# A change to a kernel

A Trainium2 kernel in raw Bass. Each change is traced through the code before it is run; then its result is given, and at the end why.

## The inputs

From the reference program:

~~~python
kernel_name = 'mk_cond_seq_d1_seqx_r2_a484a7'
~~~

The reference program's inputs, by name, type and shape:

~~~text
x: float32 [16, 512, 512]
itok_B_0_2: int32 [16]
L0_cond_w1_nr: float32 [512, 512]
L0_cond_b1_nr: float32 [512]
L0_cond_w2_nr: float32 [512, 512]
L0_cond_b2_nr: float32 [512]
L0_cond_w1_tsr: float32 [512, 512]
L0_cond_b1_tsr: float32 [512]
L0_cond_w2_tsr: float32 [512, 512]
L0_cond_b2_tsr: float32 [512]
L0_cond_w1_sr: float32 [512, 1024]
L0_cond_b1_sr: float32 [1024]
L0_cond_w2_sr: float32 [1024, 512]
L0_cond_b2_sr: float32 [512]
L0_cond_w3_sr: float32 [512, 512]
L0_cond_b3_sr: float32 [512]
L0_cond_gamma: float32 [512]
L0_cond_beta: float32 [512]
~~~

## The kernel

This version passes the check below.

~~~python
from contextlib import ExitStack
import concourse.bass as bass
from concourse import mybir
P = 128
NBATCH = 16
T = 512
H = 512
HC = H // P
TT = T // P
EPS = 1e-5
NR, TSR, SR, NONE = 0, 1, 2, 3
W1, W2, W3 = {NR: 0, SR: 8, TSR: 28}, {NR: 4, SR: 16, TSR: 32}, {SR: 24}
N_WCHUNK = 36
B1, B2 = {NR: 0, TSR: 4, SR: 8}, {SR: 16}
N_BCOL = 20
R_GAMMA, R_BETA, N_ROW = 3, 4, 5
ITEMS = [("x", 0), ("w", 0), ("x", 1)] + [("w", u) for u in range(1, N_WCHUNK // 2)]
SLOTS = [0, 1, 2, 3, 4, 0, 1, 2, 3, 4] + [0, 1, 2] * 3 + [0]
N_ITEM = len(ITEMS)
Y_ITEMS = 10
NEEDS = {NR: ITEMS.index(("w", 3)) + 1, SR: ITEMS.index(("w", 13)) + 1, TSR: N_ITEM, NONE: N_ITEM}
WOVEN = {NR: (1, 2, 2, 3, 3), SR: (0, 1, 1, 1), TSR: (), NONE: ()}
def item_before(i):
    before = [n for n in range(i) if SLOTS[n] == SLOTS[i]]
    return before[-1] if before else None
def conditional_mlp(nc, x, x_t, cond, weights, bias_cols, rows, out):
    fp32, fp32r, i32 = mybir.dt.float32, mybir.dt.float32r, mybir.dt.int32
    ALU, ACT = mybir.AluOpType, mybir.ActivationFunctionType
    ctx = ExitStack()
    with ctx:
        def sb(name, shape, dt=fp32):
            return ctx.enter_context(nc.sbuf_tensor(name, shape, dt))
        def sem(name):
            return ctx.enter_context(nc.semaphore(name))
        w_hi = sb("w_hi", [P, N_WCHUNK, H], fp32r)
        w_lo = sb("w_lo", [P, N_WCHUNK, H], fp32r)
        stage = sb("stage", [P, 3, 2, T])
        x_hi = sb("x_hi", [P, HC, T], fp32r)
        x_lo = sb("x_lo", [P, HC, T], fp32r)
        g_hi = sb("g_hi", [P, 4, T], fp32r)
        g_lo = sb("g_lo", [P, 4, T], fp32r)
        y = sb("y", [P, TT, H])
        row = sb("row", [P, N_ROW, H])
        bcol = sb("bcol", [P, N_BCOL])
        cond_sb = sb("cond_sb", [1, NBATCH], i32)
        bn = sb("bn", [P, TT, 6])
        mv = sb("mv", [P, TT, 2])
        var_eps = sb("var_eps", [P, TT])
        rstd = sb("rstd", [P, TT])
        power = sb("power", [P, TT])
        bank = [ctx.enter_context(nc.psum_tensor(f"bank{i}", [P, 512], fp32)) for i in range(8)]
        g_hi32 = g_hi[:, :, :].bitcast(fp32)
        x_hi32 = x_hi[:, :, :].bitcast(fp32)
        w_hi32 = w_hi[:, :, :].bitcast(fp32)
        s_const = sem("s_const")
        s_power = sem("s_power")
        s_full = [sem(f"s_full{i}") for i in range(5)]
        s_hi = sem("s_hi")
        s_item = sem("s_item")
        s_xs = sem("s_xs")
        s_stage = sem("s_stage")
        s_h = sem("s_h")
        s_g = sem("s_g")
        s_gs = sem("s_gs")
        s_y = sem("s_y")
        s_acc = sem("s_acc")
        s_row = [sem(f"s_row{t}") for t in range(TT)]
        s_xb = sem("s_xb")
        s_ev = sem("s_ev")
        s_bn = sem("s_bn")
        s_mv = sem("s_mv")
        s_var = sem("s_var")
        s_eps = sem("s_eps")
        s_rstd = sem("s_rstd")
        s_rstd_end = sem("s_rstd_end")
        s_v = sem("s_v")
        s_v_end = sem("s_v_end")
        s_n = sem("s_n")
        s_fin = sem("s_fin")
        s_out = [sem(f"s_out{t}") for t in range(TT)]
        def take(eng, s, n=1):
            eng.wait_ge(s, n)
            eng.sem_inc(s, -n)
        def dispatch(eng, b, body):
            c = eng.value_load(cond_sb[0:1, bass.ds(b, 1)])
            with eng.If(c == NR):
                body(NR)
            with eng.Else():
                with eng.If(c == SR):
                    body(SR)
                with eng.Else():
                    with eng.If(c == TSR):
                        body(TSR)
                    with eng.Else():
                        body(NONE)
        def over_batches(eng, step):
            step(0, True, False)
            with eng.Fori(1, NBATCH - 1) as b:
                step(b, False, False)
            step(NBATCH - 1, False, True)
        def slot(s):
            return stage[:, s, :, :] if s < 3 else y[:, 2 * (s - 3):2 * (s - 3) + 2, :]
        def n_hidden(kind):
            return {NR: 4, TSR: 4, SR: 8, NONE: 0}[kind]
        def hidden_bank(kind, j):
            if kind != SR:
                return j
            return (3, 2)[j] if j < 2 else 4 + (j - 2) % 4
        def first_items(kind, split):
            left = iter(range(NEEDS[NR], N_ITEM))
            for _ in range(NEEDS[kind] - NEEDS[NR]):
                split(next(left))
            def behind(j):
                for n in range(WOVEN[kind][j] if j < len(WOVEN[kind]) else 0):
                    split(next(left))
                if j == n_hidden(kind):
                    for i in left:
                        split(i)
            return behind
        block = ctx.enter_context(nc.Block())
        @block.sync
        def _(eng):
            x_rows = x.rearrange("b (p c) h -> b p c h", c=TT)
            out_rows = out.rearrange("b (p c) h -> b p c h", c=TT)
            x_halves = x_t.rearrange("b f p n -> (b f) p n")
            def load_slot(s, src):
                eng.dma_start(slot(s), src.rearrange("p (c n) -> p c n", c=2)).then_inc(s_full[s], 16)
            def tile_of(dram, b, t):
                return dram[bass.ds(b, 1), :, t, :].rearrange("a p h -> p (a h)")
            def store(b, t):
                take(eng, s_fin)
                eng.dma_start(tile_of(out_rows, b, t), y[:, t, :]).then_inc(s_out[t], 16)
            def load_row(b, t):
                eng.dma_start(y[:, t, :], tile_of(x_rows, b, t)).then_inc(s_row[t], 16)
            for i, (what, n) in enumerate(ITEMS):
                if item_before(i) is not None:
                    eng.wait_ge(s_item, item_before(i) + 1)
                load_slot(SLOTS[i], x_halves[n] if what == "x" else weights[n])
                if i == 4:
                    eng.dma_start(cond_sb[:, :], cond.rearrange("(a b) -> a b", a=1)).then_inc(s_const, 16)
                    eng.dma_start(bcol[:, :], bias_cols).then_inc(s_const, 16)
                    eng.dma_start(row[:, :, :], rows.rearrange("(a r) h -> a r h", a=1).to_broadcast([P, N_ROW, H])).then_inc(s_const, 16)
                if i == Y_ITEMS + 3:
                    eng.wait_ge(s_item, Y_ITEMS)
                    for t in range(TT):
                        load_row(0, t)
            for f in range(2):
                eng.wait_ge(s_item, max(n for n in range(N_ITEM) if SLOTS[n] == f) + 1)
                load_slot(f, x_halves[2 + f])
            def step(b, last=False):
                if not last:
                    for f in range(2):
                        take(eng, s_stage)
                        load_slot(f, x_halves[bass.ds(b * 2 + (2 + f), 1), :, :].rearrange("a p n -> p (a n)"))
                def reload(t):
                    take(eng, s_out[t], 16)
                    load_row(b, t)
                for t in range(TT):
                    store(b - 1, t)
                    if t >= 2:
                        reload(t - 2)
                reload(2)
                reload(3)
            with eng.Fori(1, NBATCH - 1) as b:
                step(b)
            step(NBATCH - 1, True)
            for t in range(TT):
                store(NBATCH - 1, t)
            for t in range(TT):
                take(eng, s_out[t], 16)
        @block.tensor
        def _(eng):
            def product(dst, a_hi, a_lo, b_hi, b_lo, first, final):
                eng.matmul(dst, a_hi, b_hi, start=first, stop=False)
                eng.matmul(dst, a_hi, b_lo, start=False, stop=False)
                return eng.matmul(dst, a_lo, b_hi, start=False, stop=final)
            def layer1(kind, j, staged=False):
                dst, n = bank[hidden_bank(kind, j)][:, :], bass.ts(j % HC, P)
                wide = 2 if kind == SR else 1
                for c in range(HC):
                    if staged and c % 2 == 0:
                        eng.wait_ge(s_item, 2 + c)
                    w = W1[kind] + wide * c + j // HC
                    last = product(dst, w_hi[:, w, n], w_lo[:, w, n], x_hi[:, c, :], x_lo[:, c, :], c == 0, c == HC - 1)
                last.then_inc(s_h, 1)
            def layer2_sr(j, i):
                w, n = W2[SR] + j, bass.ts(i, P)
                return product(bank[i][:, :], w_hi[:, w, n], w_lo[:, w, n], g_hi[:, j % 4, :], g_lo[:, j % 4, :], j == 0, j == 7)
            def last_layer(w, claim):
                def add(j, t):
                    n = bass.ts(t, P)
                    return product(bank[4 + t][:, :], g_hi[:, j, n], g_lo[:, j, n], w_hi[:, w + j, :], w_lo[:, w + j, :], j == 0, j == HC - 1)
                for j in range(2):
                    take(eng, s_gs)
                    for t in range(TT):
                        if claim and j == 0:
                            take(eng, s_acc)
                        add(j, t)
                take(eng, s_gs, 2)
                for t in range(TT):
                    add(2, t)
                    add(3, t).then_inc(s_y, 1)
            def step(b, first, last):
                def body(kind):
                    if not first:
                        for f in range(2):
                            take(eng, s_xs)
                            eng.sem_inc(s_stage, 1)
                    if kind == NONE:
                        return
                    if not (first and kind == NR):
                        eng.wait_ge(s_item, NEEDS[kind])
                    if kind != SR:
                        for j in range(HC):
                            layer1(kind, j, staged=first and kind == NR and j == 0)
                        if first and kind == NR:
                            eng.wait_ge(s_item, NEEDS[NR])
                        last_layer(W2[kind], claim=True)
                        return
                    for j in range(4):
                        if j == 2:
                            take(eng, s_acc, 4)
                        layer1(kind, j)
                    for j in range(6):
                        if j != 1:
                            take(eng, s_gs)
                        for i in range(HC):
                            if j == 0 and i == 2:
                                take(eng, s_gs)
                            layer2_sr(j, i)
                        if j + 4 < 8:
                            layer1(kind, j + 4)
                    take(eng, s_gs, 2)
                    for i in range(HC):
                        layer2_sr(6, i)
                        layer2_sr(7, i).then_inc(s_h, 1)
                    last_layer(W3[SR], claim=False)
                dispatch(eng, b, body)
            eng.wait_ge(s_const, 48)
            eng.sem_inc(s_acc, 4)
            over_batches(eng, step)
        @block.scalar
        def _(eng):
            def hi_slot(s, dst):
                take(eng, s_full[s], 16)
                eng.copy(dst, slot(s)).then_inc(s_hi, 1)
            def split_item(i):
                what, n = ITEMS[i]
                hi_slot(SLOTS[i], (x_hi if what == "x" else w_hi)[:, 2 * n:2 * n + 2, :])
            def gelu(psum, slot, col, landed=1):
                if landed:
                    take(eng, s_h, landed)
                b = bcol[:, col:col + 1]
                eng.activation(g_hi[:, slot, :], psum, ACT.Gelu, bias=b)
                eng.activation(psum, psum, ACT.Gelu, bias=b).then_inc(s_g, 1)
            def step(b, first, last):
                def body(kind):
                    behind = first_items(kind, split_item) if first else None
                    for j in range(n_hidden(kind)):
                        gelu(bank[hidden_bank(kind, j)][:, :], j % 4, B1[kind] + j)
                        if first:
                            behind(j)
                    if first:
                        behind(n_hidden(kind))
                    if not last:
                        for f in range(2):
                            hi_slot(f, x_hi[:, 2 * f:2 * f + 2, :])
                    if kind == SR:
                        for i in range(HC):
                            gelu(bank[i][:, :], i, B2[SR] + i, (1, 1, 2, 0)[i])
                    if last:
                        return
                    for t in range(TT):
                        take(eng, s_v)
                        take(eng, s_rstd)
                        eng.activation(y[:, t, :], y[:, t, :], ACT.Copy, scale=rstd[:, t:t + 1]).then_inc(s_n, 1)
                dispatch(eng, b, body)
            for i in range(NEEDS[NR]):
                split_item(i)
            eng.wait_ge(s_const, 48)
            over_batches(eng, step)
        @block.vector
        def _(eng):
            def lo_slot(s, lo, hi32, c):
                take(eng, s_hi)
                return eng.tensor_tensor(lo[:, c, :], slot(s), hi32[:, c, :], ALU.subtract)
            def split_item(i):
                what, n = ITEMS[i]
                lo, hi32 = (x_lo, x_hi32) if what == "x" else (w_lo, w_hi32)
                lo_slot(SLOTS[i], lo, hi32, slice(2 * n, 2 * n + 2)).then_inc(s_item, 1)
            def lo_chunk(psum, slot):
                take(eng, s_g)
                eng.tensor_tensor(g_lo[:, slot, :], psum, g_hi32[:, slot, :], ALU.subtract).then_inc(s_gs, 1)
            def residual(kind, t):
                take(eng, s_xb)
                if kind != NONE:
                    take(eng, s_y)
                    eng.tensor_tensor(y[:, t, :], bank[4 + t][:, :], y[:, t, :], ALU.add).then_inc(s_ev, 1)
            def stats(kind, t):
                if kind != NONE:
                    take(eng, s_ev)
                    eng.sem_inc(s_acc, 1)
                eng.bn_stats(bn[:, t, :], y[:, t, :]).then_inc(s_bn, 1)
            def moments(kind, t):
                take(eng, s_bn)
                eng.bn_aggr(mv[:, t, :], bn[:, t, :]).then_inc(s_mv, 1)
            def centre(kind, t, done):
                take(eng, s_mv)
                eng.sem_inc(s_var, 1)
                eng.scalar_tensor_tensor(out=y[:, t, :], in0=y[:, t, :], scalar=mv[:, t, 0:1], in1=row[:, R_GAMMA, :],
                                         op0=ALU.subtract, op1=ALU.mult).then_inc(done, 1)
            def finish(t):
                take(eng, s_v_end)
                take(eng, s_rstd_end)
                eng.scalar_tensor_tensor(out=y[:, t, :], in0=y[:, t, :], scalar=rstd[:, t:t + 1], in1=row[:, R_BETA, :],
                                         op0=ALU.mult, op1=ALU.add).then_inc(s_fin, 1)
            def step(b, first, last):
                def body(kind):
                    behind = first_items(kind, split_item) if first else None
                    for j in range(n_hidden(kind)):
                        lo_chunk(bank[hidden_bank(kind, j)][:, :], j % 4)
                        if first:
                            behind(j)
                    if first:
                        behind(n_hidden(kind))
                    if not last:
                        for f in range(2):
                            lo_slot(f, x_lo, x_hi32, slice(2 * f, 2 * f + 2)).then_inc(s_xs, 1)
                    if kind == SR:
                        for i in range(HC):
                            lo_chunk(bank[i][:, :], i)
                    if last:
                        for t in range(TT + 1):
                            if t < TT:
                                residual(kind, t)
                            if t > 0:
                                finish_later = t - 1
                                centre(kind, finish_later, s_v_end)
                            if t < TT:
                                stats(kind, t)
                                moments(kind, t)
                            if t > 0:
                                finish(t - 1)
                        return
                    for t in range(0, TT, 2):
                        residual(kind, t)
                        residual(kind, t + 1)
                        stats(kind, t)
                        stats(kind, t + 1)
                        moments(kind, t)
                        moments(kind, t + 1)
                        centre(kind, t, s_v)
                        centre(kind, t + 1, s_v)
                dispatch(eng, b, body)
            for i in range(NEEDS[NR]):
                split_item(i)
            eng.wait_ge(s_const, 48)
            over_batches(eng, step)
        @block.gpsimd
        def _(eng):
            eng.memset(power[:, :], -0.5).then_inc(s_power, 1)
            eng.wait_ge(s_power, 1)
            eng.wait_ge(s_const, 48)
            def step(b, first, last):
                def body(kind):
                    for t in range(TT):
                        take(eng, s_row[t], 16)
                        if kind == NONE:
                            eng.sem_inc(s_xb, 1)
                        else:
                            eng.tensor_tensor(y[:, t, :], y[:, t, :], row[:, kind, :], ALU.add).then_inc(s_xb, 1)
                dispatch(eng, b, body)
                n = 1 if last else 2
                for t in range(0, TT, n):
                    take(eng, s_var, n)
                    eng.tensor_scalar(var_eps[:, t:t + n], mv[:, t:t + n, 1], EPS, None, ALU.add).then_inc(s_eps, 1)
                    take(eng, s_eps)
                    eng.tensor_tensor(rstd[:, t:t + n], var_eps[:, t:t + n], power[:, t:t + n], ALU.pow).then_inc(
                        s_rstd_end if last else s_rstd, n)
                if not last:
                    for t in range(TT):
                        take(eng, s_n)
                        eng.tensor_tensor(y[:, t, :], y[:, t, :], row[:, R_BETA, :], ALU.add).then_inc(s_fin, 1)
            over_batches(eng, step)
def kernel(x, itok_B_0_2, L0_cond_w1_nr, L0_cond_b1_nr, L0_cond_w2_nr, L0_cond_b2_nr, L0_cond_w1_tsr, L0_cond_b1_tsr,
           L0_cond_w2_tsr, L0_cond_b2_tsr, L0_cond_w1_sr, L0_cond_b1_sr, L0_cond_w2_sr, L0_cond_b2_sr, L0_cond_w3_sr,
           L0_cond_b3_sr, L0_cond_gamma, L0_cond_beta):
    import numpy as np
    import concourse.bacc as bacc
    from concourse.bass_utils import run_bass_kernel_spmd
    x = np.ascontiguousarray(x)
    def by_column(w):
        h, n = w.shape
        return np.asarray(w).reshape(P, HC, n // H, H).transpose(1, 2, 0, 3).reshape(-1, P, H)
    def by_chunk(w):
        return np.asarray(w).reshape(-1, P, H)
    chunks = np.concatenate([
        by_column(L0_cond_w1_nr), by_chunk(L0_cond_w2_nr), by_column(L0_cond_w1_sr), by_chunk(L0_cond_w2_sr),
        by_chunk(L0_cond_w3_sr), by_column(L0_cond_w1_tsr), by_chunk(L0_cond_w2_tsr)])
    arrays = {
        "x": x,
        "x_t": np.ascontiguousarray(
            x.reshape(NBATCH, P, TT, P, HC).transpose(0, 4, 3, 2, 1).reshape(NBATCH, 2, 2, P, T).transpose(0, 1, 3, 2, 4)
        ).reshape(NBATCH, 2, P, 2 * T),
        "cond": np.ascontiguousarray(itok_B_0_2),
        "weights": np.ascontiguousarray(chunks.reshape(N_WCHUNK // 2, 2, P, H).transpose(0, 2, 1, 3)).reshape(-1, P, 2 * H),
        "bias_cols": np.ascontiguousarray(np.concatenate([
            np.asarray(L0_cond_b1_nr), np.asarray(L0_cond_b1_tsr), np.asarray(L0_cond_b1_sr), np.asarray(L0_cond_b2_sr)]).reshape(N_BCOL, P).T),
        "rows": np.stack([np.asarray(a) for a in (L0_cond_b2_nr, L0_cond_b2_tsr, L0_cond_b3_sr, L0_cond_gamma, L0_cond_beta)]),
    }
    nc = bacc.Bacc("TRN2", target_bir_lowering=False, num_devices=1)
    args = [nc.dram_tensor(n, a.shape, mybir.dt.from_np(a.dtype), kind="ExternalInput").ap() for n, a in arrays.items()]
    out = nc.dram_tensor("out", x.shape, mybir.dt.float32, kind="ExternalOutput").ap()
    conditional_mlp(nc, *args, out)
    result = run_bass_kernel_spmd(nc, [arrays], core_ids=[0])
    return result.results[0]["out"]
~~~

## The check

Each version is built for the chip and then run in the instruction-level simulator with its race detector on. The run must end, and the outputs must be finite and agree with the reference within bounds. A version can fail by a data race, a semaphore race, a deadlock, NaN or inf, wrong values, a read of memory that it has not written, or a refusal by the build. The simulator fills memory that was never written with NaN and refuses most reads of bytes that still belong to an earlier tile.

## Change 1, to the kernel above

~~~diff
--- before.py
+++ after.py
@@ -14,15 +14,22 @@
 B1, B2 = {NR: 0, TSR: 4, SR: 8}, {SR: 16}
 N_BCOL = 20
 R_GAMMA, R_BETA, N_ROW = 3, 4, 5
-ITEMS = [("x", 0), ("w", 0), ("x", 1)] + [("w", u) for u in range(1, N_WCHUNK // 2)]
-SLOTS = [0, 1, 2, 3, 4, 0, 1, 2, 3, 4] + [0, 1, 2] * 3 + [0]
-N_ITEM = len(ITEMS)
-Y_ITEMS = 10
-NEEDS = {NR: ITEMS.index(("w", 3)) + 1, SR: ITEMS.index(("w", 13)) + 1, TSR: N_ITEM, NONE: N_ITEM}
-WOVEN = {NR: (1, 2, 2, 3, 3), SR: (0, 1, 1, 1), TSR: (), NONE: ()}
-def item_before(i):
-    before = [n for n in range(i) if SLOTS[n] == SLOTS[i]]
-    return before[-1] if before else None
+PAIRS = {"nr": 0, "sr": 4, "tsr": 14}
+EARLY = [("x0", 0), ("nr", 0), ("x0", 1), ("nr", 1), ("nr", 2), ("nr", 3),
+         ("sr", 0), ("sr", 1), ("sr", 2), ("sr", 3)]
+EARLY_SLOTS = [0, 1, 2, 3, 4, 0, 1, 2, 3, 4]
+N_PROLOGUE = 6
+SR_REST = [("sr", n) for n in range(4, 10)]
+X1, TSR_ALL = [("x1", 0), ("x1", 1)], [("tsr", n) for n in range(4)]
+def late_loads(kind):
+    if kind == NR:
+        return list(zip(X1 + SR_REST + TSR_ALL, [0, 1] + [2, 0, 1, 2, 0, 1] + [2, 0, 1, 2]))
+    return list(zip(SR_REST + TSR_ALL + X1, [2, 0, 1, 2, 0, 1] + [2, 0, 1, 2] + [0, 1]))
+def late_splits(kind):
+    rest = EARLY[N_PROLOGUE:]
+    if kind == NR:
+        return rest[:1], [rest[1:3], rest[3:], [], []], SR_REST[4:]
+    return rest + SR_REST, [[]] * 8, []
 def conditional_mlp(nc, x, x_t, cond, weights, bias_cols, rows, out):
     fp32, fp32r, i32 = mybir.dt.float32, mybir.dt.float32r, mybir.dt.int32
     ALU, ACT = mybir.AluOpType, mybir.ActivationFunctionType
@@ -53,10 +60,13 @@
         x_hi32 = x_hi[:, :, :].bitcast(fp32)
         w_hi32 = w_hi[:, :, :].bitcast(fp32)
         s_const = sem("s_const")
+        s_cond = sem("s_cond")
+        s_bias = sem("s_bias")
+        s_affine = sem("s_affine")
         s_power = sem("s_power")
         s_full = [sem(f"s_full{i}") for i in range(5)]
         s_hi = sem("s_hi")
-        s_item = sem("s_item")
+        s_split = {g: sem(f"s_split_{g}") for g in ("x0", "x1", "nr", "sr", "tsr")}
         s_xs = sem("s_xs")
         s_stage = sem("s_stage")
         s_h = sem("s_h")
@@ -70,7 +80,7 @@
         s_bn = sem("s_bn")
         s_mv = sem("s_mv")
         s_var = sem("s_var")
-        s_eps = sem("s_eps")
+        s_own = sem("s_own")
         s_rstd = sem("s_rstd")
         s_rstd_end = sem("s_rstd_end")
         s_v = sem("s_v")
@@ -106,23 +116,23 @@
             if kind != SR:
                 return j
             return (3, 2)[j] if j < 2 else 4 + (j - 2) % 4
-        def first_items(kind, split):
-            left = iter(range(NEEDS[NR], N_ITEM))
-            for _ in range(NEEDS[kind] - NEEDS[NR]):
-                split(next(left))
-            def behind(j):
-                for n in range(WOVEN[kind][j] if j < len(WOVEN[kind]) else 0):
-                    split(next(left))
-                if j == n_hidden(kind):
-                    for i in left:
-                        split(i)
-            return behind
+        def operand(item):
+            group, n = item
+            if group in PAIRS:
+                n += PAIRS[group]
+            c = slice(2 * n, 2 * n + 2)
+            if group in PAIRS:
+                return w_hi[:, c, :], w_lo[:, c, :], w_hi32[:, c, :]
+            return x_hi[:, c, :], x_lo[:, c, :], x_hi32[:, c, :]
+        def slot_of(kind):
+            return {**dict(zip(EARLY, EARLY_SLOTS)), **dict(late_loads(kind))}
         block = ctx.enter_context(nc.Block())
         @block.sync
         def _(eng):
             x_rows = x.rearrange("b (p c) h -> b p c h", c=TT)
             out_rows = out.rearrange("b (p c) h -> b p c h", c=TT)
             x_halves = x_t.rearrange("b f p n -> (b f) p n")
+            eng.dma_start(cond_sb[:, :], cond.rearrange("(a b) -> a b", a=1)).then_inc(s_cond, 16)
             def load_slot(s, src):
                 eng.dma_start(slot(s), src.rearrange("p (c n) -> p c n", c=2)).then_inc(s_full[s], 16)
             def tile_of(dram, b, t):
@@ -132,21 +142,37 @@
                 eng.dma_start(tile_of(out_rows, b, t), y[:, t, :]).then_inc(s_out[t], 16)
             def load_row(b, t):
                 eng.dma_start(y[:, t, :], tile_of(x_rows, b, t)).then_inc(s_row[t], 16)
-            for i, (what, n) in enumerate(ITEMS):
-                if item_before(i) is not None:
-                    eng.wait_ge(s_item, item_before(i) + 1)
-                load_slot(SLOTS[i], x_halves[n] if what == "x" else weights[n])
-                if i == 4:
-                    eng.dma_start(cond_sb[:, :], cond.rearrange("(a b) -> a b", a=1)).then_inc(s_const, 16)
+            def load_item(item, s, former):
+                group, n = item
+                if former:
+                    eng.wait_ge(s_split[former[0]], former[1] + 1)
+                load_slot(s, weights[PAIRS[group] + n] if group in PAIRS else x_halves[n + (2 if group == "x1" else 0)])
+            def load_broadcast(first, end, s):
+                eng.dma_start(row[:, first:end, :], rows.rearrange("(a r) h -> a r h", a=1)[:, first:end, :].to_broadcast(
+                    [P, end - first, H])).then_inc(s, 16)
+            in_slot = {}
+            for i, (item, s) in enumerate(zip(EARLY, EARLY_SLOTS)):
+                load_item(item, s, in_slot.get(s))
+                in_slot[s] = item
+                if i == 2:
                     eng.dma_start(bcol[:, :], bias_cols).then_inc(s_const, 16)
-                    eng.dma_start(row[:, :, :], rows.rearrange("(a r) h -> a r h", a=1).to_broadcast([P, N_ROW, H])).then_inc(s_const, 16)
-                if i == Y_ITEMS + 3:
-                    eng.wait_ge(s_item, Y_ITEMS)
-                    for t in range(TT):
-                        load_row(0, t)
-            for f in range(2):
-                eng.wait_ge(s_item, max(n for n in range(N_ITEM) if SLOTS[n] == f) + 1)
-                load_slot(f, x_halves[2 + f])
+            def body(kind):
+                held = dict(in_slot)
+                for i, (item, s) in enumerate(late_loads(kind)):
+                    if i == 2:
+                        load_broadcast(0, R_GAMMA, s_bias)
+                        for t in range(TT):
+                            if t % 2 == 0:
+                                y_item = in_slot[3 + t // 2]
+                                eng.wait_ge(s_split[y_item[0]], y_item[1] + 1)
+                            load_row(0, t)
+                    if i == 4:
+                        load_broadcast(R_GAMMA, N_ROW, s_affine)
+                    load_item(item, s, held[s])
+                    held[s] = item
+                for f in range(2):
+                    eng.wait_ge(s_split[held[f][0]], held[f][1] + 1)
+            dispatch(eng, 0, body)
             def step(b, last=False):
                 if not last:
                     for f in range(2):
@@ -179,7 +205,8 @@
                 wide = 2 if kind == SR else 1
                 for c in range(HC):
                     if staged and c % 2 == 0:
-                        eng.wait_ge(s_item, 2 + c)
+                        eng.wait_ge(s_split["x0"], c // 2 + 1)
+                        eng.wait_ge(s_split["nr"], c // 2 + 1)
                     w = W1[kind] + wide * c + j // HC
                     last = product(dst, w_hi[:, w, n], w_lo[:, w, n], x_hi[:, c, :], x_lo[:, c, :], c == 0, c == HC - 1)
                 last.then_inc(s_h, 1)
@@ -208,19 +235,24 @@
                             eng.sem_inc(s_stage, 1)
                     if kind == NONE:
                         return
-                    if not (first and kind == NR):
-                        eng.wait_ge(s_item, NEEDS[kind])
+                    if kind == SR:
+                        eng.wait_ge(s_split["sr"], 4)
+                    if kind == TSR:
+                        eng.wait_ge(s_split["tsr"], 4)
+                    if first and kind != NR:
+                        eng.wait_ge(s_split["x0"], 2)
                     if kind != SR:
                         for j in range(HC):
                             layer1(kind, j, staged=first and kind == NR and j == 0)
-                        if first and kind == NR:
-                            eng.wait_ge(s_item, NEEDS[NR])
+                        if kind == NR:
+                            eng.wait_ge(s_split["nr"], 4)
                         last_layer(W2[kind], claim=True)
                         return
                     for j in range(4):
                         if j == 2:
                             take(eng, s_acc, 4)
                         layer1(kind, j)
+                    eng.wait_ge(s_split["sr"], 8)
                     for j in range(6):
                         if j != 1:
                             take(eng, s_gs)
@@ -234,9 +266,10 @@
                     for i in range(HC):
                         layer2_sr(6, i)
                         layer2_sr(7, i).then_inc(s_h, 1)
+                    eng.wait_ge(s_split["sr"], 10)
                     last_layer(W3[SR], claim=False)
                 dispatch(eng, b, body)
-            eng.wait_ge(s_const, 48)
+            eng.wait_ge(s_cond, 16)
             eng.sem_inc(s_acc, 4)
             over_batches(eng, step)
         @block.scalar
@@ -244,9 +277,8 @@
             def hi_slot(s, dst):
                 take(eng, s_full[s], 16)
                 eng.copy(dst, slot(s)).then_inc(s_hi, 1)
-            def split_item(i):
-                what, n = ITEMS[i]
-                hi_slot(SLOTS[i], (x_hi if what == "x" else w_hi)[:, 2 * n:2 * n + 2, :])
+            def split_item(item, s):
+                hi_slot(s, operand(item)[0])
             def gelu(psum, slot, col, landed=1):
                 if landed:
                     take(eng, s_h, landed)
@@ -255,14 +287,20 @@
                 eng.activation(psum, psum, ACT.Gelu, bias=b).then_inc(s_g, 1)
             def step(b, first, last):
                 def body(kind):
-                    behind = first_items(kind, split_item) if first else None
+                    before, behind, final = late_splits(kind) if first else ([], [[]] * 8, [])
+                    slots = slot_of(kind)
+                    for item in before:
+                        split_item(item, slots[item])
                     for j in range(n_hidden(kind)):
                         gelu(bank[hidden_bank(kind, j)][:, :], j % 4, B1[kind] + j)
-                        if first:
-                            behind(j)
+                        for item in behind[j]:
+                            split_item(item, slots[item])
                     if first:
-                        behind(n_hidden(kind))
-                    if not last:
+                        for item in X1:
+                            split_item(item, slots[item])
+                        for item in SR_REST[:4] if kind == NR else []:
+                            split_item(item, slots[item])
+                    elif not last:
                         for f in range(2):
                             hi_slot(f, x_hi[:, 2 * f:2 * f + 2, :])
                     if kind == SR:
@@ -274,20 +312,22 @@
                         take(eng, s_v)
                         take(eng, s_rstd)
                         eng.activation(y[:, t, :], y[:, t, :], ACT.Copy, scale=rstd[:, t:t + 1]).then_inc(s_n, 1)
+                    for item in final:
+                        split_item(item, slots[item])
                 dispatch(eng, b, body)
-            for i in range(NEEDS[NR]):
-                split_item(i)
-            eng.wait_ge(s_const, 48)
+            for item, s in zip(EARLY[:N_PROLOGUE], EARLY_SLOTS):
+                split_item(item, s)
+            eng.wait_ge(s_const, 16)
+            eng.wait_ge(s_cond, 16)
             over_batches(eng, step)
         @block.vector
         def _(eng):
-            def lo_slot(s, lo, hi32, c):
+            def lo_slot(s, lo, hi32):
                 take(eng, s_hi)
-                return eng.tensor_tensor(lo[:, c, :], slot(s), hi32[:, c, :], ALU.subtract)
-            def split_item(i):
-                what, n = ITEMS[i]
-                lo, hi32 = (x_lo, x_hi32) if what == "x" else (w_lo, w_hi32)
-                lo_slot(SLOTS[i], lo, hi32, slice(2 * n, 2 * n + 2)).then_inc(s_item, 1)
+                return eng.tensor_tensor(lo, slot(s), hi32, ALU.subtract)
+            def split_item(item, s):
+                _, lo, hi32 = operand(item)
+                lo_slot(s, lo, hi32).then_inc(s_split[item[0]], 1)
             def lo_chunk(psum, slot):
                 take(eng, s_g)
                 eng.tensor_tensor(g_lo[:, slot, :], psum, g_hi32[:, slot, :], ALU.subtract).then_inc(s_gs, 1)
@@ -316,16 +356,26 @@
                                          op0=ALU.mult, op1=ALU.add).then_inc(s_fin, 1)
             def step(b, first, last):
                 def body(kind):
-                    behind = first_items(kind, split_item) if first else None
+                    before, behind, final = late_splits(kind) if first else ([], [[]] * 8, [])
+                    slots = slot_of(kind)
+                    for item in before:
+                        split_item(item, slots[item])
                     for j in range(n_hidden(kind)):
                         lo_chunk(bank[hidden_bank(kind, j)][:, :], j % 4)
-                        if first:
-                            behind(j)
+                        for item in behind[j]:
+                            split_item(item, slots[item])
                     if first:
-                        behind(n_hidden(kind))
-                    if not last:
+                        for item in X1:
+                            split_item(item, slots[item])
+                        eng.wait_ge(s_split["x1"], 2)
+                        eng.sem_inc(s_xs, 2)
+                        for item in SR_REST[:4] if kind == NR else []:
+                            split_item(item, slots[item])
+                        eng.wait_ge(s_affine, 16)
+                    elif not last:
                         for f in range(2):
-                            lo_slot(f, x_lo, x_hi32, slice(2 * f, 2 * f + 2)).then_inc(s_xs, 1)
+                            c = slice(2 * f, 2 * f + 2)
+                            lo_slot(f, x_lo[:, c, :], x_hi32[:, c, :]).then_inc(s_xs, 1)
                     if kind == SR:
                         for i in range(HC):
                             lo_chunk(bank[i][:, :], i)
@@ -351,36 +401,50 @@
                         moments(kind, t + 1)
                         centre(kind, t, s_v)
                         centre(kind, t + 1, s_v)
+                    for item in final:
+                        split_item(item, slots[item])
                 dispatch(eng, b, body)
-            for i in range(NEEDS[NR]):
-                split_item(i)
-            eng.wait_ge(s_const, 48)
+            for item, s in zip(EARLY[:N_PROLOGUE], EARLY_SLOTS):
+                split_item(item, s)
+            eng.wait_ge(s_cond, 16)
             over_batches(eng, step)
         @block.gpsimd
         def _(eng):
             eng.memset(power[:, :], -0.5).then_inc(s_power, 1)
             eng.wait_ge(s_power, 1)
-            eng.wait_ge(s_const, 48)
+            eng.wait_ge(s_cond, 16)
+            eng.wait_ge(s_bias, 16)
             def step(b, first, last):
                 def body(kind):
+                    def split_tsr():
+                        for item in TSR_ALL:
+                            hi, lo, hi32 = operand(item)
+                            s = slot_of(kind)[item]
+                            take(eng, s_full[s], 16)
+                            eng.tensor_copy(hi, slot(s)).then_inc(s_own, 1)
+                            take(eng, s_own)
+                            eng.tensor_tensor(lo, slot(s), hi32, ALU.subtract).then_inc(s_split["tsr"], 1)
                     for t in range(TT):
                         take(eng, s_row[t], 16)
                         if kind == NONE:
                             eng.sem_inc(s_xb, 1)
                         else:
                             eng.tensor_tensor(y[:, t, :], y[:, t, :], row[:, kind, :], ALU.add).then_inc(s_xb, 1)
-                dispatch(eng, b, body)
-                n = 1 if last else 2
-                for t in range(0, TT, n):
-                    take(eng, s_var, n)
-                    eng.tensor_scalar(var_eps[:, t:t + n], mv[:, t:t + n, 1], EPS, None, ALU.add).then_inc(s_eps, 1)
-                    take(eng, s_eps)
-                    eng.tensor_tensor(rstd[:, t:t + n], var_eps[:, t:t + n], power[:, t:t + n], ALU.pow).then_inc(
-                        s_rstd_end if last else s_rstd, n)
-                if not last:
-                    for t in range(TT):
+                    if first and kind != NR:
+                        split_tsr()
+                    n = 1 if last else 2
+                    for t in range(0, TT, n):
+                        take(eng, s_var, n)
+                        eng.tensor_scalar(var_eps[:, t:t + n], mv[:, t:t + n, 1], EPS, None, ALU.add).then_inc(s_own, 1)
+                        take(eng, s_own)
+                        eng.tensor_tensor(rstd[:, t:t + n], var_eps[:, t:t + n], power[:, t:t + n], ALU.pow).then_inc(
+                            s_rstd_end if last else s_rstd, n)
+                    for t in range(0 if last else TT):
                         take(eng, s_n)
                         eng.tensor_tensor(y[:, t, :], y[:, t, :], row[:, R_BETA, :], ALU.add).then_inc(s_fin, 1)
+                    if first and kind == NR:
+                        split_tsr()
+                dispatch(eng, b, body)
             over_batches(eng, step)
 def kernel(x, itok_B_0_2, L0_cond_w1_nr, L0_cond_b1_nr, L0_cond_w2_nr, L0_cond_b2_nr, L0_cond_w1_tsr, L0_cond_b1_tsr,
            L0_cond_w2_tsr, L0_cond_b2_tsr, L0_cond_w1_sr, L0_cond_b1_sr, L0_cond_w2_sr, L0_cond_b2_sr, L0_cond_w3_sr,
~~~

### Trace

1. The diff, hunk by hunk.
- Constants: `ITEMS`/`SLOTS`/`NEEDS`/`WOVEN` become `EARLY`, `late_loads(kind)` and `late_splits(kind)`.
- Semaphores: `s_cond`, `s_bias`, `s_affine`, `s_own` and five `s_split` are added. `s_item` and `s_eps` go.
- `operand` and `slot_of` replace `first_items`.
- Sync: the `cond_sb` load moves to the front, and ten early loads follow. Then comes a new `dispatch(eng, 0, body)` with kind-dependent late loads, and `row` is loaded in two parts.
- Tensor: waits go to `s_split[...]`, and the start wait becomes `s_cond`.
- Scalar and vector: splits are per item, with x1 for batch 1, the SR rest, and a `final` list. Vector also waits on `s_affine`.
- GpSimd: it waits on `s_cond` and `s_bias`, splits the four tsr pairs itself through `s_full[s]`, and its tail moves inside `body`.

2. Early loads. Slots are 0,1,2,3,4,0,1,2,3,4. Trip 0 loads x0/0 into slot 0 with no wait. Trip 5 loads nr/3 into slot 0 after `s_split["x0"]` >= 1. Trip 9 loads sr/3 into slot 4 after the former item nr/1, so `s_split["nr"]` >= 2. Those former items are indices 0 to 4, all split in the scalar and vector prologues (`N_PROLOGUE = 6`). There is no cycle here.

3. Who orders `cond_sb` before each reader? The writer is `eng.dma_start(cond_sb[:, :], ...).then_inc(s_cond, 16)` on sync. Every `dispatch` reads it through `eng.value_load(cond_sb[0:1, bass.ds(b, 1)])`.
- Tensor, scalar, vector and GpSimd each have `eng.wait_ge(s_cond, 16)` before `over_batches`.
- Sync now also calls `dispatch(eng, 0, body)`. Between its cond load and this call stand only `load_item` waits on `s_split` and the `bcol` load. No `s_cond` wait appears on sync.

4. Could the `s_split` waits carry that order indirectly? Sync's last one is `s_split["nr"]` >= 2, raised by vector inside its prologue. Vector's own `eng.wait_ge(s_cond, 16)` comes after the prologue, and so does scalar's. The prologue consumes only `s_full` and `s_hi`. So no chain runs from the `s_cond` increment to the sync read.

5. Could issue order on sync suffice? The Trainium skill's DMA page says completion is not FIFO per issuing engine, and names the completion semaphore as the order that a kernel author has. The same page describes a semaphore write as landing after earlier writes of its SDMA engine. A later 128-partition load that uses all sixteen engines may therefore imply in practice that cond has landed. In time, cond will very likely have landed, since five splits precede the read. That makes the value probably right. It does not give the read a semaphore edge from cond's own DMA, which is what a race detector follows. The read of `cond_sb` on sync is therefore unordered with its DMA write, for every kind of batch 0.

6. Late loads, kind NR. The list is x1/0→0, x1/1→1, sr4→2, sr5→0, sr6→1, sr7→2, sr8→0, sr9→1, tsr0→2, tsr1→0, tsr2→1, tsr3→2.
- Rows load at i = 2 after sr2 and sr3 are split (slots 3 and 4, the bytes of `y`). The NR splits reach sr3 at `behind[1]`.
- The affine rows load at i = 4, before sr6. Vector waits on `s_affine` after sr7, whose load needs only the sr4 split.
- tsr1 needs sr8, split in `final` after centring. tsr3 needs tsr0, split by GpSimd. Sync ends waiting for tsr1 and tsr2.
- Nothing in batch 0 needs a store, so there is no deadlock while each waiter gets its own item.

7. Does each waiter get its own item on `s_full`? Scalar takes `s_full[s]`, and now GpSimd takes it too, in `split_tsr`.
- NR: GpSimd enters after four `s_n`. At that point scalar has taken sr7 from slot 2, so tsr0 is safe. For tsr1 GpSimd waits on `s_full[0]` >= 16, while scalar may still stand before its take of sr8 on the same semaphore. Sync holds tsr1's load until sr8 is split, but nothing holds GpSimd's wait. The increment of sr8 can meet either wait.
- SR, TSR and NONE: the list is sr4→2, sr5→0, rows, sr6→1, sr7→2, and so on. GpSimd enters once its rows are done and waits on `s_full[2]` for tsr0. Scalar still has sr7 to take from `s_full[2]`. Both wait on the same load. GpSimd could copy sr7's bytes as tsr0, or both could decrement.
- This is a second fault, a semaphore race, and it lies later in time than the sync dispatch.

8. x1 over x0. Scalar writes `x_hi` for batch 1 after its last layer-1 `gelu`. That has taken `s_h` for all of layer 1 (4 for NR and TSR, 8 for SR), so PE has read x0. For the `x_lo` write, vector's `lo_chunk` waits on `s_g`, which follows `s_h`. The two `s_xs` given by `eng.sem_inc(s_xs, 2)` follow `eng.wait_ge(s_split["x1"], 2)`, so the writes have completed. This closes.

9. PE waits. SR waits for `sr` 4 before layer 1, 8 before layer 2 and 10 before layer 3. W1 of SR is chunks 8 to 15, pairs sr0 to sr3. W2 is 16 to 23, pairs sr4 to sr7. W3 is 24 to 27, pairs sr8 and sr9. TSR is 28 to 35, pairs 14 to 17, matching `PAIRS`. These counts agree, and NR's staged waits plus `nr` 4 cover chunks 0 to 7.

10. Rows and bias. GpSimd waits on `s_bias` before `row[:, kind, :]`. `R_GAMMA` is read by vector behind `s_affine`. `R_BETA` on GpSimd follows vector's centring through `s_v` and `s_n`. Scalar waits on `s_const` 16 for `bcol`. All are covered.

11. GpSimd operands. The new copy and subtract touch only `stage`, `w_hi` and `w_lo`, all SBUF. The lo step follows `take(eng, s_own)`, which satisfies the GpSimd page's warning about cores reading behind one another. `s_own` is serial on one engine.

12. Weighing. Two faults stand. The read of `cond_sb` by sync's new dispatch has no wait on `s_cond`. It is reached on every schedule and for every kind, before the late loads begin. The shared `s_full` waits between scalar and GpSimd come later and are a semaphore race. The forecast is a data race on `cond_sb`. What remains open is whether the detector grants order through later DMAs of the same queue; the semaphore race would then be the one met.

Verdict before the run: it fails with a data race (chance of passing: 6 in 100).

### Result

The version failed with a semaphore race.

~~~text
SemaphoreRace: Pool (I-3820) waits for semaphore $105 s_full0 >= 16 but is not ordered after Activation (I-2013) (decremented it to 0), which can make it false again: on hardware the wait may pass before that, after it, or never.
~~~

## Trying a fix

Step 7 found it: the message's Pool wait I-3820 is `take(eng, s_full[s], 16)` in `split_tsr`, unordered after Activation I-2013's decrement of $105 `s_full0`. Pool needs its own per-slot semaphores. Step 3's missing `s_cond` wait on sync is mended too.

~~~diff
--- before.py
+++ after.py
@@ -66,4 +66,5 @@
         s_power = sem("s_power")
         s_full = [sem(f"s_full{i}") for i in range(5)]
+        s_tsr = [sem(f"s_tsr{i}") for i in range(3)]
         s_hi = sem("s_hi")
         s_split = {g: sem(f"s_split_{g}") for g in ("x0", "x1", "nr", "sr", "tsr")}
@@ -134,6 +135,6 @@
             x_halves = x_t.rearrange("b f p n -> (b f) p n")
             eng.dma_start(cond_sb[:, :], cond.rearrange("(a b) -> a b", a=1)).then_inc(s_cond, 16)
-            def load_slot(s, src):
-                eng.dma_start(slot(s), src.rearrange("p (c n) -> p c n", c=2)).then_inc(s_full[s], 16)
+            def load_slot(s, src, full=s_full):
+                eng.dma_start(slot(s), src.rearrange("p (c n) -> p c n", c=2)).then_inc(full[s], 16)
             def tile_of(dram, b, t):
                 return dram[bass.ds(b, 1), :, t, :].rearrange("a p h -> p (a h)")
@@ -147,5 +148,6 @@
                 if former:
                     eng.wait_ge(s_split[former[0]], former[1] + 1)
-                load_slot(s, weights[PAIRS[group] + n] if group in PAIRS else x_halves[n + (2 if group == "x1" else 0)])
+                load_slot(s, weights[PAIRS[group] + n] if group in PAIRS else x_halves[n + (2 if group == "x1" else 0)],
+                          s_tsr if group == "tsr" else s_full)
             def load_broadcast(first, end, s):
                 eng.dma_start(row[:, first:end, :], rows.rearrange("(a r) h -> a r h", a=1)[:, first:end, :].to_broadcast(
@@ -173,4 +175,5 @@
                 for f in range(2):
                     eng.wait_ge(s_split[held[f][0]], held[f][1] + 1)
+            eng.wait_ge(s_cond, 16)
             dispatch(eng, 0, body)
             def step(b, last=False):
@@ -421,5 +424,5 @@
                             hi, lo, hi32 = operand(item)
                             s = slot_of(kind)[item]
-                            take(eng, s_full[s], 16)
+                            take(eng, s_tsr[s], 16)
                             eng.tensor_copy(hi, slot(s)).then_inc(s_own, 1)
                             take(eng, s_own)
~~~

Only tsr loads now raise `s_tsr`, and only Pool takes it. In slot 2, tsr3's load follows tsr0's split, so two loads never share a count. `s_full` returns to scalar alone, and each of its loads follows the former split. The `s_cond` wait needs only the first DMA, so it adds no cycle. Three more semaphores fit. What remains is a second fault hidden behind this message; the traced handoffs make one unlikely. Chance of passing: 85 in 100.

The patched version passed the check.

The run confirms that the patch cures the shared wait, with the patched version not run on a chip. It keeps the late loads and gives up no overlap there. The `s_cond` wait on sync adds order that full counts of later loads already carry by the DMA page. Its need is not shown.

## Why change 1 failed

The deciding rule, from the message, is that a wait must not be left unordered with a decrement that can make it false again: it must come after that decrement, or, as inside `take`, the decrement after the wait. The original kernel had one consumer of `s_full`: scalar.

The likely pair is, for an NR batch 0, Pool's wait for `tsr1` and scalar's take of `sr8`. Sync delays the `tsr1` load until `sr8` is split, but `sr8`'s own load already brings the semaphore to 16, and that count satisfies either wait.

By the code, a chip could be harmed: had Pool won, it would copy `sr8` bytes as `tsr1` and consume the count. Scalar would then wait for a count that sync cannot supply before `sr8` is split. Under NR, scalar's take of `sr8` directly follows its last `s_n`, while Pool still has an add and all of `tsr0` to do, so such harm needs unusual timing. For the other kinds step 7 gives the earlier meeting on `s_full[2]`. Neither was run.

The trace in hindsight. Step 7 found the failing wait, but step 12 ranked it second, behind a fault that does not hold by the DMA page. Steps 2 and 4 also misread sync's last early wait: slot 4 held `nr/2`, not `nr/1`, so trip 9 waits for `s_split["nr"]` >= 3. The argument does not turn on it.

Steps 3 to 5 claimed a race on `cond_sb` because sync has no `s_cond` wait. Step 4 is right that no wait on `s_cond` leads to the read, but wrong that the `s_split` waits carry no order from the cond load. That load is issued first on sync. The early loads span 128 partitions, so by the DMA page they use all sixteen engines, and each engine's semaphore write lands only after its earlier writes. Their full `s_full` counts reach scalar, then vector's `s_split`, then sync's `eng.wait_ge(s_split[former[0]], former[1] + 1)` before the dispatch. Step 5 stated this rule and set it aside by assuming that the detector follows only the DMA's own semaphore.

The patched version adds the `s_cond` wait, so its pass does not show whether the detector grants that order. The failing run reported no data race.

To carry over. When a second engine starts to consume a counted semaphore that another engine waits on and decrements, check that each wait is ordered after the other engine's earlier decrement; ordering the later load alone is not enough. Before calling a DMA result unordered, trace whether full counts of later DMAs of the same queue over the same engines already reach the reader.
